# A change to a kernel

A Trainium2 kernel in raw Bass. Each change is traced through the code before it is run; then its result is given, and at the end why.

## The inputs

From the reference program:

~~~python
kernel_name = 'mk_conv_seq_d2_conv_nchw512_r4_376f6e'
~~~

The reference program's inputs, by name, type and shape:

~~~text
x: float32 [16, 128, 16, 16]
L0_conv_text_emb: float32 [192]
L0_conv_density_w: float32 [128]
L0_conv_density_b: float32 []
L0_conv_sparse_w: float32 [64, 128]
L0_conv_sparse_b: float32 [64]
L0_conv_text_w: float32 [64, 192]
L0_conv_text_b: float32 [64]
L0_conv_out_w: float32 [128, 64]
L0_conv_out_b: float32 [128]
L1_conv_Wq: float32 [16, 128]
L1_conv_bq: float32 [16]
L1_conv_Wk: float32 [16, 128]
L1_conv_bk: float32 [16]
L1_conv_Wv: float32 [128, 128]
L1_conv_bv: float32 [128]
L1_conv_gamma: float32 [1]
~~~

## The kernel

This version passes the check below.

~~~python
from contextlib import ExitStack
import concourse.bass as bass
from concourse import mybir
from concourse.alu_op_type import AluOpType as ALU
ACT = mybir.ActivationFunctionType
AX = mybir.AxisListType
F32 = mybir.dt.float32
BF16 = mybir.dt.bfloat16
U32 = mybir.dt.uint32
TOPK = 25
SIGMOID_IS_ONE = 16.635532
SIGMOID_IS_ZERO = -88.72284
TAKEN = -3.0e38
KEY_COPIES = [3, 2, 1]
def parameter_columns(C, E, T, D):
    widths = [("density_w", 1), ("density_b", 1), ("gamma", 1), ("bv", 1), ("out_b", 1), ("bqk", 1),
              ("wvT", C), ("wqkT", 2 * D), ("outwT", C), ("sparse_w", C), ("sparse_b", 1), ("text_b", 1),
              ("text_wT", 2 * E), ("emb", 2)]
    at, columns = 0, {}
    for name, width in widths:
        columns[name] = slice(at, at + width)
        at += width
    return columns, at
def sparse_fusion_attention(nc, x, params, E, T, D, out):
    B, C, H, W = x.shape
    HW = H * W
    QUAD = 32
    GB = 128 // QUAD
    G = B // GB
    PB = 2
    NP = B // PB
    JC = HW // 128
    NS = sum(KEY_COPIES)
    KP = NS * D
    STACK_DMAS = 2 * len(KEY_COPIES)
    STACK_LOADS = [[0, 1], [2, 3]]
    HB = B // 2
    VC = C + 1
    assert C == 128 and 2 * D == QUAD and B == G * GB and KP + QUAD == 128
    COLS, PAR_COLS = parameter_columns(C, E, T, D)
    PAR_EARLY = COLS["outwT"].start
    parts_dram = nc.dram_tensor("parts_dram", (3, D, 2, B, HW), BF16, kind="Internal").ap()
    part_write = parts_dram.rearrange("t d s b n -> t b (d s) n")
    part_read = parts_dram.rearrange("t d s b n -> s (t d) (b n)")
    x_view = x.rearrange("b c h w -> c b (h w)")
    out_view = out.rearrange("b c h w -> c b (h w)")
    with ExitStack() as ctx:
        def sb(name, shape, dt=F32):
            return ctx.enter_context(nc.sbuf_tensor(name, shape, dt))
        def sem(name):
            return ctx.enter_context(nc.semaphore(name))
        bank = [ctx.enter_context(nc.psum_tensor(f"bank{i}", [128, 512], F32)) for i in range(8)]
        def block_of(name, rows):
            return par[0:rows, COLS[name]]
        tok = sb("tok", [128, B, HW])
        fused = sb("fused", [128, B, HW])
        par = sb("par", [128, PAR_COLS])
        density_w_col, density_b_col = block_of("density_w", C), block_of("density_b", 128)
        gamma_col, bv_col, out_b_col = block_of("gamma", C), block_of("bv", C), block_of("out_b", C)
        bqk_col = block_of("bqk", 128)
        wvT_raw, wqkT, outwT = block_of("wvT", C), block_of("wqkT", C), block_of("outwT", E)
        sparse_rows = block_of("sparse_w", E)
        sparse_b_col, text_b_col = block_of("sparse_b", E), block_of("text_b", E)
        text_wT, emb_cols = block_of("text_wT", T // 2), block_of("emb", T // 2)
        wvT = sb("wvT", [C, C])
        gbv = sb("gbv", [C, 1])
        fuseT = sb("fuseT", [C, C])
        e_sum = sb("e_sum", [E, 1])
        c_col = sb("c_col", [C, 1])
        table_loader = sb("table_loader", [C, 1])
        dens_w = sb("dens_w", [C, 2, QUAD])
        ident = sb("ident", [128, 128])
        key_a = sb("key_a", [128, 2, HW])
        key_b = sb("key_b", [128, 2, HW])
        top8 = sb("top8", [128, 8])
        last8 = sb("last8", [128, 8])
        mask = sb("mask", [128, 2, HW], BF16)
        sel = sb("sel", [128, HB, 128], BF16)
        rem1 = sb("rem1", [128, 2, HW])
        parts = sb("parts", [128, G, 3, HW], BF16)
        q_stack = sb("q_stack", [128, B, HW], BF16)
        k_stack = sb("k_stack", [128, B, HW], BF16)
        val = sb("val", [128, B, JC, VC])
        neg_max = sb("neg_max", [128, 2, JC, QUAD], BF16)
        ident16 = sb("ident16", [128, 128], BF16)
        ew = sb("ew", [128, 2, JC, HW])
        rsum = sb("rsum", [128, 2, JC])
        att = sb("att", [128, 2, JC, C])
        MASK_BANK = [3, 4, 3, 4, 3, 4, 1, 2]
        x_in = [sem(f"x_in{i}") for i in range(NP)]
        par_in = [sem("par_in0"), sem("par_in1")]
        dens_w_zero = sem("dens_w_zero")
        dens_w_ready = sem("dens_w_ready")
        ident_zero = sem("ident_zero")
        ident_ready = sem("ident_ready")
        sel_zero = sem("sel_zero")
        const_ready = sem("const_ready")
        shift_const = sem("shift_const")
        wvT_ready = sem("wvT_ready")
        fuse_done = sem("fuse_done")
        fuse_ready = sem("fuse_ready")
        text_done = sem("text_done")
        text_ready = sem("text_ready")
        c_done = sem("c_done")
        c_ready = sem("c_ready")
        logits_done = sem("logits_done")
        keys_ready = sem("keys_ready")
        topk_step = sem("topk_step")
        mask_ready = sem("mask_ready")
        fused_done = sem("fused_done")
        fused_ready = sem("fused_ready")
        bcast_done = sem("bcast_done")
        tok_ready = sem("tok_ready")
        qk_done = sem("qk_done")
        qk_ready = sem("qk_ready")
        p0_ready = sem("p0_ready")
        r1_ready = sem("r1_ready")
        p1_ready = sem("p1_ready")
        p2_ready = sem("p2_ready")
        parts_out = [sem(f"parts_out{n}") for n in range(len(STACK_LOADS))]
        stack_in = [sem(f"stack_in{n}") for n in range(len(STACK_LOADS))]
        val_done = sem("val_done")
        val_ready = sem("val_ready")
        s_done = sem("s_done")
        max_ready = sem("max_ready")
        shift_done = sem("shift_done")
        shift_ready = sem("shift_ready")
        st_done = sem("st_done")
        ew_ready = sem("ew_ready")
        att_done = sem("att_done")
        rsum_ready = sem("rsum_ready")
        att_ready = sem("att_ready")
        back_done = sem("back_done")
        res_ready = sem("res_ready")
        stored = sem("stored")
        block = ctx.enter_context(nc.Block())
        @block.sync
        def _(sp):
            sp.dma_start(par[:, 0:PAR_EARLY], params[:, 0:PAR_EARLY]).then_inc(par_in[0], 16)
            for i in range(NP):
                sp.dma_start(tok[:, PB * i:PB * (i + 1), :],
                             x_view[:, PB * i:PB * (i + 1), :]).then_inc(x_in[i], 16)
                if i == 0:
                    sp.dma_start(par[:, PAR_EARLY:], params[:, PAR_EARLY:]).then_inc(par_in[1], 16)
            for n, groups in enumerate(STACK_LOADS):
                for g in groups:
                    for t, ready in enumerate((p0_ready, p1_ready, p2_ready)):
                        sp.wait_ge(ready, g + 1)
                        sp.dma_start(part_write[t, GB * g:GB * (g + 1)], parts[:, g, t, :]
                                     ).then_inc(parts_out[n], 16)
                sp.wait_ge(parts_out[n], 16 * 3 * len(groups))
                lo, hi = GB * groups[0], GB * (groups[-1] + 1)
                queries, keys = part_read[0, :, HW * lo:HW * hi], part_read[1, :, HW * lo:HW * hi]
                for part, copies in enumerate(KEY_COPIES):
                    first = D * sum(KEY_COPIES[:part])
                    rows = slice(first, first + D * copies)
                    sp.dma_start(q_stack[rows, lo:hi, :], queries[0:D * copies]).then_inc(stack_in[n], 16)
                    sp.dma_start(k_stack[rows, lo:hi, :],
                                 keys[D * part:D * (part + 1)].unsqueeze(0).to_broadcast(
                                     [copies, D, HW * (hi - lo)])).then_inc(stack_in[n], 16)
            def store(b):
                sp.wait_ge(res_ready, b + 1)
                sp.dma_start(out_view[:, b, :], tok[:, b, :]).then_inc(stored, 16)
            with sp.Fori(0, B - 2) as b:
                store(b)
            store(B - 2)
            store(B - 1)
            sp.wait_ge(stored, 16 * B)
        @block.gpsimd
        def _(pool):
            pool.memset(sel[:], 0.0).then_inc(sel_zero, 1)
            pool.wait_ge(sel_zero, 1)
            sel_view = sel[:].rearrange("p (g j) n -> p g j n", j=GB)
            pool.affine_select(out=sel_view, in_=sel_view, compare_op=ALU.not_equal, fill=1.0, base=0,
                               pattern=[[-1, 2], [-QUAD, GB], [0, 128]], channel_multiplier=1)
            pool.memset(val[:, :, :, C:VC], 1.0).then_inc(const_ready, 1)
            pool.memset(ident[:], 0.0).then_inc(ident_zero, 1)
            pool.wait_ge(ident_zero, 1)
            pool.affine_select(out=ident[:], in_=ident[:], compare_op=ALU.not_equal, fill=1.0, base=0,
                               pattern=[[-1, 128]], channel_multiplier=1).then_inc(ident_ready, 1)
            pool.wait_ge(ident_ready, 1)
            pool.tensor_copy(ident16[:], ident[:]).then_inc(shift_const, 1)
            pool.wait_ge(shift_const, 1)
            pool.memset(neg_max[:], 0.0).then_inc(shift_const, 1)
            pool.wait_ge(shift_const, 2)
            pool.memset(k_stack[KP:128], 1.0).then_inc(shift_const, 1)
            pool.wait_ge(shift_const, 3)
            for g in range(G):
                pool.wait_ge(p1_ready, g + 1)
                pool.tensor_tensor(parts[:, g, 2, :], rem1[:, g % 2, :], parts[:, g, 1, :], ALU.subtract
                                   ).then_inc(p2_ready, 1)
        @block.scalar
        def _(act):
            act.wait_ge(par_in[0], 16)
            act.activation(table_loader[:], gamma_col, ACT.Exp)
            act.wait_ge(c_done, 1)
            act.activation(c_col[:], bank[7][:, 0:1], ACT.Identity, bias=out_b_col).then_inc(c_ready, 1)
            act.wait_ge(c_ready, 1)
            def fused_out(i):
                act.wait_ge(fused_done, i + 1)
                act.activation(fused[:, PB * i:PB * (i + 1), :],
                               bank[1 + i % 2][:].rearrange("p (b n) -> p b n", b=PB),
                               ACT.Identity, bias=c_col[:]).then_inc(fused_ready, 1)
            def first_part(g):
                act.wait_ge(qk_done, g + 1)
                act.activation(parts[:, g, 0, :], bank[5 + g % 2][:, 0:HW], ACT.Identity, bias=bqk_col
                               ).then_inc(p0_ready, 1)
            def second_part(g):
                act.wait_ge(r1_ready, g + 1)
                act.copy(parts[:, g, 1, :], rem1[:, g % 2, :]).then_inc(p1_ready, 1)
            def val_out(i):
                act.wait_ge(val_done, i + 1)
                act.copy(val[:, PB * i:PB * (i + 1), :, 0:C],
                         bank[7 * (1 - i % 2)][:].rearrange("p (b j n) -> p b j n", b=PB, j=JC)
                         ).then_inc(val_ready, 1)
            for i in range(4):
                fused_out(i)
            first_part(0)
            fused_out(4)
            second_part(0)
            first_part(1)
            fused_out(5)
            second_part(1)
            fused_out(6)
            fused_out(7)
            act.wait_ge(const_ready, 1)
            for i in range(NP // 2):
                val_out(i)
            first_part(2)
            second_part(2)
            val_out(4)
            first_part(3)
            second_part(3)
            val_out(5)
            def exp_step(b, s, reused):
                act.wait_ge(st_done, b + 1)
                if reused:
                    act.wait_ge(att_done, b - 1)
                act.activation(ew[:, s], bank[3 + s][:].rearrange("p (j n) -> p j n", j=JC), ACT.Exp
                               ).then_inc(ew_ready, 1)
            def shift_out(b, s):
                act.wait_ge(shift_done, b + 1)
                act.copy(q_stack[KP:128, b, :], bank[1 + s][KP:128, 0:HW]).then_inc(shift_ready, 1)
            shift_out(0, 0)
            val_out(6)
            shift_out(1, 1)
            exp_step(0, 0, False)
            shift_out(2, 0)
            exp_step(1, 1, False)
            val_out(7)
            with act.Fori(1, B // 2 - 1) as i:
                for s in range(2):
                    shift_out(2 * i + s + 1, 1 - s)
                    exp_step(2 * i + s, s, True)
            shift_out(B - 1, 1)
            exp_step(B - 2, 0, True)
            exp_step(B - 1, 1, True)
        @block.vector
        def _(dve):
            steps = [0]
            def chain(ins):
                steps[0] += 1
                ins.then_inc(topk_step, 1)
                dve.wait_ge(topk_step, steps[0])
            dve.memset(dens_w[:], 0.0).then_inc(dens_w_zero, 1)
            dve.memset(last8[:], TAKEN)
            dve.wait_ge(dens_w_zero, 1)
            dve.wait_ge(par_in[0], 16)
            for g in range(2):
                last = dve.tensor_copy(dens_w[:, g, g:g + 1], density_w_col)
            last.then_inc(dens_w_ready, 1)
            dve.tensor_scalar(wvT[:], wvT_raw, gamma_col, None, ALU.mult)
            dve.tensor_tensor(gbv[:], bv_col, gamma_col, ALU.mult).then_inc(wvT_ready, 1)
            dve.wait_ge(par_in[1], 16)
            dve.wait_ge(text_done, 1)
            dve.tensor_scalar(e_sum[:], bank[7][0:E, 0:1], sparse_b_col, text_b_col, ALU.add, ALU.add
                              ).then_inc(text_ready, 1)
            dve.wait_ge(fuse_done, 1)
            dve.tensor_copy(fuseT[:], bank[6][:, 0:C]).then_inc(fuse_ready, 1)
            def token_step(i):
                pair = slice(PB * i, PB * (i + 1))
                dve.wait_ge(fused_ready, i + 1)
                dve.wait_ge(bcast_done, i + 1)
                dve.copy_predicated(tok[:, pair, :],
                                    bank[MASK_BANK[i]][:].rearrange("p (b n) -> p b n", b=PB).bitcast(U32),
                                    fused[:, pair, :]).then_inc(tok_ready, 1)
            def remainder(g):
                dve.wait_ge(p0_ready, g + 1)
                if g >= 2:
                    dve.wait_ge(p2_ready, g - 1)
                dve.scalar_tensor_tensor(out=rem1[:, g % 2, :], in0=bank[5 + g % 2][:, 0:HW],
                                         scalar=bqk_col, in1=parts[:, g, 0, :],
                                         op0=ALU.add, op1=ALU.subtract).then_inc(r1_ready, 1)
            def keys_out(h):
                dve.wait_ge(logits_done, h + 1)
                chain(dve.tensor_scalar(key_b[:, h], bank[5 * h][:, 0:HW], density_b_col, SIGMOID_IS_ONE,
                                        ALU.add, ALU.min))
                dve.tensor_scalar(key_a[:, h], key_b[:, h], SIGMOID_IS_ZERO, None, ALU.max
                                  ).then_inc(keys_ready, 1)
                dve.wait_ge(keys_ready, h + 1)
            def top_k_round(h, r):
                keys, free = (key_a, key_b) if r % 2 == 0 else (key_b, key_a)
                chain(dve.max(top8[:], keys[:, h]))
                chain(dve.match_replace(out=free[:, h], in_to_replace=top8[:], in_values=keys[:, h],
                                        imm_value=TAKEN))
            def top_k_last(h):
                chain(dve.max(top8[:], key_b[:, h]))
                chain(dve.tensor_copy(last8[:, 0:TOPK % 8], top8[:, 0:TOPK % 8]))
                chain(dve.match_replace(out=key_a[:, h], in_to_replace=last8[:], in_values=key_b[:, h],
                                        imm_value=TAKEN))
                dve.tensor_scalar(mask[:, h], key_a[:, h], TAKEN, None, ALU.is_equal
                                  ).then_inc(mask_ready, 1)
            assert TOPK // 8 == 3
            keys_out(0)
            for r in range(3):
                top_k_round(0, r)
            top_k_last(0)
            keys_out(1)
            for i in range(NP // 2):
                token_step(i)
            remainder(0)
            top_k_round(1, 0)
            remainder(1)
            top_k_round(1, 1)
            top_k_round(1, 2)
            top_k_last(1)
            for i in range(NP // 2, NP):
                token_step(i)
            remainder(2)
            remainder(3)
            def max_step(b, s):
                dve.wait_ge(s_done, b + 1)
                dve.tensor_reduce(neg_max[:, s, :, 0], bank[1 + s][:].rearrange("p (c n) -> p c n", c=JC),
                                  axis=AX.X, op=ALU.max, negate=True).then_inc(max_ready, 1)
            def norm_step(b, s):
                o = bank[5 + s][:].rearrange("p (c n) -> p c n", c=JC)
                dve.wait_ge(att_done, b + 1)
                dve.reciprocal(rsum[:, s, :], o[:, :, C]).then_inc(rsum_ready, 1)
                dve.wait_ge(rsum_ready, b + 1)
                dve.tensor_tensor(att[:, s], o[:, :, 0:C],
                                  rsum[:, s, :].unsqueeze(2).to_broadcast([128, JC, C]),
                                  ALU.mult).then_inc(att_ready, 1)
            def result_step(b, s):
                dve.wait_ge(back_done, b + 1)
                dve.scalar_tensor_tensor(out=tok[:, b, :], in0=bank[7 * (1 - s)][:, 0:HW],
                                         scalar=gbv[:], in1=tok[:, b, :],
                                         op0=ALU.add, op1=ALU.add).then_inc(res_ready, 1)
            dve.wait_ge(wvT_ready, 1)
            dve.wait_ge(shift_const, 3)
            for b in range(4):
                max_step(b, b % 2)
            norm_step(0, 0)
            max_step(4, 0)
            norm_step(1, 1)
            result_step(0, 0)
            with dve.Fori(1, B // 2 - 2) as i:
                for s in range(2):
                    max_step(2 * i + s + 3, 1 - s)
                    norm_step(2 * i + s, s)
                    result_step(2 * i + s - 1, 1 - s)
            for b in range(B - 4, B):
                if b + 3 < B:
                    max_step(b + 3, (b + 3) % 2)
                norm_step(b, b % 2)
                result_step(b - 1, (b - 1) % 2)
            result_step(B - 1, (B - 1) % 2)
        @block.tensor
        def _(pe):
            def density(g):
                for j in range(GB):
                    if j % PB == 0:
                        pe.wait_ge(x_in[(GB * g + j) // PB], 16)
                    last = pe.matmul(bank[5 * (g // 2)][QUAD * j:QUAD * (j + 1), 0:HW],
                                     dens_w[:, g % 2, :], tok[:, GB * g + j, :],
                                     start=g % 2 == 0, stop=g % 2 == 1)
                if g % 2 == 1:
                    last.then_inc(logits_done, 1)
            def fuse(i):
                if i >= 2:
                    pe.wait_ge(fused_ready, i - 1)
                pe.matmul(bank[1 + i % 2][:], fuseT[:],
                          tok[:, PB * i:PB * (i + 1), :].rearrange("p b n -> p (b n)"),
                          start=True, stop=True).then_inc(fused_done, 1)
            pe.wait_ge(dens_w_ready, 1)
            density(0)
            pe.wait_ge(par_in[1], 16)
            for t in range(2):
                last = pe.matmul(bank[7][0:E, 0:1], text_wT[:, E * t:E * (t + 1)], emb_cols[:, t:t + 1],
                                 start=t == 0, stop=t == 1)
            last.then_inc(text_done, 1)
            pe.matmul(bank[6][:, 0:C], sparse_rows, outwT, start=True, stop=True).then_inc(fuse_done, 1)
            density(1)
            pe.wait_ge(fuse_ready, 1)
            fuse(0)
            pe.wait_ge(text_ready, 1)
            pe.matmul(bank[7][:, 0:1], outwT, e_sum[:], start=True, stop=True).then_inc(c_done, 1)
            density(2)
            density(3)
            fuse(1)
            fuse(2)
            def broadcast(i):
                if i in (2, 3, 4, 5):
                    pe.wait_ge(tok_ready, i - 1)
                if i == 6:
                    pe.wait_ge(fused_ready, NP)
                for b in range(PB * i, PB * (i + 1)):
                    last = pe.matmul(bank[MASK_BANK[i]][:, HW * (b % PB):HW * (b % PB + 1)],
                                     sel[:, b % HB, :], mask[:, b // HB], start=True, stop=True)
                last.then_inc(bcast_done, 1)
            def project(g):
                if g == 0:
                    pe.wait_ge(keys_ready, 2)
                if g >= 2:
                    pe.wait_ge(r1_ready, g - 1)
                for j in range(GB):
                    if j % PB == 0:
                        pe.wait_ge(tok_ready, (GB * g + j) // PB + 1)
                    last = pe.matmul(bank[5 + g % 2][QUAD * j:QUAD * (j + 1), 0:HW], wqkT,
                                     tok[:, GB * g + j, :], start=True, stop=True)
                last.then_inc(qk_done, 1)
            def values(i):
                if i == 0:
                    pe.wait_ge(c_ready, 1)
                    pe.wait_ge(wvT_ready, 1)
                if i >= 2:
                    pe.wait_ge(val_ready, i - 1)
                for c in range(PB * JC):
                    last = pe.matmul(bank[7 * (1 - i % 2)][:, 128 * c:128 * (c + 1)],
                                     tok[:, PB * i + c // JC, 128 * (c % JC):128 * (c % JC + 1)],
                                     wvT[:], start=True, stop=True)
                last.then_inc(val_done, 1)
            pe.wait_ge(const_ready, 1)
            pe.wait_ge(mask_ready, 1)
            broadcast(0)
            broadcast(1)
            fuse(3)
            broadcast(2)
            project(0)
            broadcast(3)
            fuse(4)
            project(1)
            fuse(5)
            fuse(6)
            fuse(7)
            values(0)
            values(1)
            pe.wait_ge(mask_ready, 2)
            for i in range(NP // 2, NP):
                broadcast(i)
            values(2)
            values(3)
            project(2)
            values(4)
            project(3)
            values(5)
            def scores(b, s):
                for c in range(JC):
                    last = pe.matmul(bank[1 + s][:, HW * c:HW * (c + 1)],
                                     q_stack[0:KP, b, 128 * c:128 * (c + 1)], k_stack[0:KP, b, :],
                                     start=True, stop=True)
                last.then_inc(s_done, 1)
            def shift(b, s):
                pe.wait_ge(max_ready, b + 1)
                for c in range(JC):
                    last = pe.matmul(bank[1 + s][KP:128, 128 * c:128 * (c + 1)], neg_max[:, s, c, :],
                                     ident16[:], start=True, stop=True)
                last.then_inc(shift_done, 1)
            def scores_transposed(b, s, reused):
                pe.wait_ge(shift_ready, b + 1)
                if reused:
                    pe.wait_ge(ew_ready, b - 1)
                for c in range(JC):
                    last = pe.matmul(bank[3 + s][:, HW * c:HW * (c + 1)],
                                     k_stack[:, b, 128 * c:128 * (c + 1)], q_stack[:, b, :],
                                     start=True, stop=True)
                last.then_inc(st_done, 1)
            def attend(b, s, reused):
                pe.wait_ge(ew_ready, b + 1)
                if reused:
                    pe.wait_ge(att_ready, b - 1)
                for c in range(JC):
                    for j in range(JC):
                        last = pe.matmul(bank[5 + s][:, HW * c:HW * c + VC],
                                         ew[:, s, j, 128 * c:128 * (c + 1)], val[:, b, j, :],
                                         start=j == 0, stop=j == JC - 1)
                last.then_inc(att_done, 1)
            def back(b, s, reused):
                pe.wait_ge(att_ready, b + 1)
                if reused:
                    pe.wait_ge(res_ready, b - 1)
                for c in range(JC):
                    last = pe.transpose(bank[7 * (1 - s)][:, 128 * c:128 * (c + 1)], att[:, s, c, :],
                                        ident[:])
                last.then_inc(back_done, 1)
            def step(b, s):
                scores_transposed(b + 1, 1 - s, True)
                scores(b + 3, 1 - s)
                shift(b + 2, s)
                attend(b, s, True)
                back(b - 1, 1 - s, True)
            pe.wait_ge(stack_in[0], 16 * STACK_DMAS)
            pe.wait_ge(tok_ready, NP)
            pe.wait_ge(shift_const, 3)
            scores(0, 0)
            scores(1, 1)
            values(6)
            shift(0, 0)
            shift(1, 1)
            scores_transposed(0, 0, False)
            scores(2, 0)
            scores_transposed(1, 1, False)
            scores(3, 1)
            shift(2, 0)
            values(7)
            pe.wait_ge(r1_ready, G)
            pe.wait_ge(val_ready, NP - 2)
            attend(0, 0, False)
            scores_transposed(2, 0, True)
            scores(4, 0)
            shift(3, 1)
            attend(1, 1, False)
            pe.wait_ge(val_ready, NP)
            pe.wait_ge(ident_ready, 1)
            back(0, 0, False)
            with pe.Fori(1, HB // 2 - 2) as i:
                step(2 * i, 0)
                step(2 * i + 1, 1)
            step(HB - 4, 0)
            pe.wait_ge(stack_in[1], 16 * STACK_DMAS)
            step(HB - 3, 1)
            with pe.Fori(HB // 2 - 1, B // 2 - 2) as i:
                step(2 * i, 0)
                step(2 * i + 1, 1)
            step(B - 4, 0)
            for b in range(B - 3, B):
                if b + 1 < B:
                    scores_transposed(b + 1, (b + 1) % 2, True)
                if b + 2 < B:
                    shift(b + 2, b % 2)
                attend(b, b % 2, True)
                back(b - 1, (b - 1) % 2, True)
            back(B - 1, 1, True)
_OUTS = [((16, 128, 16, 16), 'float32')]
def kernel(x, L0_conv_text_emb, L0_conv_density_w, L0_conv_density_b, L0_conv_sparse_w, L0_conv_sparse_b,
           L0_conv_text_w, L0_conv_text_b, L0_conv_out_w, L0_conv_out_b, L1_conv_Wq, L1_conv_bq, L1_conv_Wk,
           L1_conv_bk, L1_conv_Wv, L1_conv_bv, L1_conv_gamma):
    import numpy as _np
    import concourse.bacc as _bacc
    from concourse import mybir as _mybir
    from concourse.bass_utils import run_bass_kernel_spmd as _run
    C, E, T, D = x.shape[1], L0_conv_sparse_w.shape[0], L0_conv_text_w.shape[1], L1_conv_Wq.shape[0]
    columns, width = parameter_columns(C, E, T, D)
    params = _np.zeros((128, width), _np.float32)
    a = _np.asarray
    params[:, columns["density_w"]] = a(L0_conv_density_w)[:, None]
    params[:, columns["density_b"]] = a(L0_conv_density_b)
    params[:, columns["gamma"]] = a(L1_conv_gamma)[0]
    params[:, columns["bv"]] = a(L1_conv_bv)[:, None]
    params[:, columns["out_b"]] = a(L0_conv_out_b)[:, None]
    for row in range(0, 128, 2 * D):
        params[row:row + 2 * D:2, columns["bqk"]] = a(L1_conv_bq)[:, None]
        params[row + 1:row + 2 * D:2, columns["bqk"]] = a(L1_conv_bk)[:, None]
    params[:, columns["wvT"]] = a(L1_conv_Wv).T
    first = columns["wqkT"].start
    params[:, first:first + 2 * D:2] = a(L1_conv_Wq).T
    params[:, first + 1:first + 2 * D:2] = a(L1_conv_Wk).T
    params[0:E, columns["outwT"]] = a(L0_conv_out_w).T
    params[0:E, columns["sparse_w"]] = a(L0_conv_sparse_w)
    params[0:E, columns["sparse_b"]] = a(L0_conv_sparse_b)[:, None]
    params[0:E, columns["text_b"]] = a(L0_conv_text_b)[:, None]
    for t in range(2):
        first = columns["text_wT"].start + E * t
        params[0:T // 2, first:first + E] = a(L0_conv_text_w)[:, T // 2 * t:T // 2 * (t + 1)].T
        params[0:T // 2, columns["emb"].start + t] = a(L0_conv_text_emb)[T // 2 * t:T // 2 * (t + 1)]
    nc = _bacc.Bacc("TRN2", target_bir_lowering=False, num_devices=1)
    arrays = {"in_x_dram": _np.ascontiguousarray(x), "in_params_dram": params}
    ins = [nc.dram_tensor(name, v.shape, _mybir.dt.from_np(v.dtype), kind="ExternalInput").ap()
           for name, v in arrays.items()]
    outs = [nc.dram_tensor(f"out_{i}_dram", shape, _mybir.dt.from_np(_np.dtype(dtype)), kind="ExternalOutput").ap()
            for i, (shape, dtype) in enumerate(_OUTS)]
    sparse_fusion_attention(nc, *ins, E, T, D, *outs)
    r = _run(nc, [arrays], core_ids=[0])
    got = tuple(r.results[0][f"out_{i}_dram"] for i in range(len(_OUTS)))
    return got[0]
~~~

## The check

Each version is built for the chip and then run in the instruction-level simulator with its race detector on. The run must end, and the outputs must be finite and agree with the reference within bounds. A version can fail by a data race, a semaphore race, a deadlock, NaN or inf, wrong values, a read of memory that it has not written, or a refusal by the build. The simulator fills memory that was never written with NaN and refuses most reads of bytes that still belong to an earlier tile. The race detector takes semaphore waits and drains, with what follows from them, as order. Queue order serves between TensorE's matmuls and transposes, except in the row-tile case below; on another engine it does not order a compute instruction's write after an earlier compute instruction's read, whatever the distance. It also counts as data races, when nothing orders them, two engines on one PSUM bank and 32-partition quadrant, reads included; two matmuls from different row tiles of one tiling mode into one bank and quadrant; and two Pool instructions in which different Q7 cores both read or both write the same 16 partitions, the cores being counted from each operand's start partition. A wait on an engine's compute instruction covers its earlier compute instructions. Most reads of SBUF or PSUM bytes last written under another tensor's name are refused, padding included.

## Change 1, to the kernel above

~~~diff
--- before.py
+++ after.py
@@ -86,6 +86,7 @@
         ew = sb("ew", [128, 2, JC, HW])
         rsum = sb("rsum", [128, 2, JC])
         att = sb("att", [128, 2, JC, C])
+        LAST_ATT_BANK, LAST_BACK_BANK = [bank[6], bank[1]], [bank[0], bank[2]]
         MASK_BANK = [3, 4, 3, 4, 3, 4, 1, 2]
         x_in = [sem(f"x_in{i}") for i in range(NP)]
         par_in = [sem("par_in0"), sem("par_in1")]
@@ -164,8 +165,11 @@
             with sp.Fori(0, B - 2) as b:
                 store(b)
             store(B - 2)
-            store(B - 1)
-            sp.wait_ge(stored, 16 * B)
+            for c in range(JC):
+                pixels = slice(128 * c, 128 * (c + 1))
+                sp.wait_ge(res_ready, B + c)
+                sp.dma_start(out_view[:, B - 1, pixels], tok[:, B - 1, pixels]).then_inc(stored, 16)
+            sp.wait_ge(stored, 16 * (B - 1 + JC))
         @block.gpsimd
         def _(pool):
             pool.memset(sel[:], 0.0).then_inc(sel_zero, 1)
@@ -332,18 +336,20 @@
                 dve.wait_ge(s_done, b + 1)
                 dve.tensor_reduce(neg_max[:, s, :, 0], bank[1 + s][:].rearrange("p (c n) -> p c n", c=JC),
                                   axis=AX.X, op=ALU.max, negate=True).then_inc(max_ready, 1)
-            def norm_step(b, s):
-                o = bank[5 + s][:].rearrange("p (c n) -> p c n", c=JC)
-                dve.wait_ge(att_done, b + 1)
-                dve.reciprocal(rsum[:, s, :], o[:, :, C]).then_inc(rsum_ready, 1)
-                dve.wait_ge(rsum_ready, b + 1)
-                dve.tensor_tensor(att[:, s], o[:, :, 0:C],
-                                  rsum[:, s, :].unsqueeze(2).to_broadcast([128, JC, C]),
+            def norm_step(b, s, c0=0, c1=JC, nth=None, o_bank=None):
+                nth = b if nth is None else nth
+                o = (o_bank or bank[5 + s])[:].rearrange("p (c n) -> p c n", c=JC)[:, c0:c1]
+                dve.wait_ge(att_done, nth + 1)
+                dve.reciprocal(rsum[:, s, c0:c1], o[:, :, C]).then_inc(rsum_ready, 1)
+                dve.wait_ge(rsum_ready, nth + 1)
+                dve.tensor_tensor(att[:, s, c0:c1], o[:, :, 0:C],
+                                  rsum[:, s, c0:c1].unsqueeze(2).to_broadcast([128, c1 - c0, C]),
                                   ALU.mult).then_inc(att_ready, 1)
-            def result_step(b, s):
-                dve.wait_ge(back_done, b + 1)
-                dve.scalar_tensor_tensor(out=tok[:, b, :], in0=bank[7 * (1 - s)][:, 0:HW],
-                                         scalar=gbv[:], in1=tok[:, b, :],
+            def result_step(b, s, c0=0, c1=JC, nth=None, back_bank=None):
+                pixels = slice(128 * c0, 128 * c1)
+                dve.wait_ge(back_done, (b if nth is None else nth) + 1)
+                dve.scalar_tensor_tensor(out=tok[:, b, pixels], in0=(back_bank or bank[7 * (1 - s)])[:, pixels],
+                                         scalar=gbv[:], in1=tok[:, b, pixels],
                                          op0=ALU.add, op1=ALU.add).then_inc(res_ready, 1)
             dve.wait_ge(wvT_ready, 1)
             dve.wait_ge(shift_const, 3)
@@ -358,12 +364,16 @@
                     max_step(2 * i + s + 3, 1 - s)
                     norm_step(2 * i + s, s)
                     result_step(2 * i + s - 1, 1 - s)
-            for b in range(B - 4, B):
+            for b in range(B - 4, B - 1):
                 if b + 3 < B:
                     max_step(b + 3, (b + 3) % 2)
                 norm_step(b, b % 2)
                 result_step(b - 1, (b - 1) % 2)
-            result_step(B - 1, (B - 1) % 2)
+            norm_step(B - 1, 1, 0, 1, B - 1, LAST_ATT_BANK[0])
+            result_step(B - 2, 0)
+            norm_step(B - 1, 1, 1, 2, B, LAST_ATT_BANK[1])
+            result_step(B - 1, 1, 0, 1, B - 1, LAST_BACK_BANK[0])
+            result_step(B - 1, 1, 1, 2, B, LAST_BACK_BANK[1])
         @block.tensor
         def _(pe):
             def density(g):
@@ -474,23 +484,23 @@
                                      k_stack[:, b, 128 * c:128 * (c + 1)], q_stack[:, b, :],
                                      start=True, stop=True)
                 last.then_inc(st_done, 1)
-            def attend(b, s, reused):
+            def attend(b, s, reused, c0=0, c1=JC, o_bank=None):
                 pe.wait_ge(ew_ready, b + 1)
                 if reused:
                     pe.wait_ge(att_ready, b - 1)
-                for c in range(JC):
+                for c in range(c0, c1):
                     for j in range(JC):
-                        last = pe.matmul(bank[5 + s][:, HW * c:HW * c + VC],
+                        last = pe.matmul((o_bank or bank[5 + s])[:, HW * c:HW * c + VC],
                                          ew[:, s, j, 128 * c:128 * (c + 1)], val[:, b, j, :],
                                          start=j == 0, stop=j == JC - 1)
                 last.then_inc(att_done, 1)
-            def back(b, s, reused):
-                pe.wait_ge(att_ready, b + 1)
+            def back(b, s, reused, c0=0, c1=JC, nth=None, back_bank=None):
+                pe.wait_ge(att_ready, (b if nth is None else nth) + 1)
                 if reused:
                     pe.wait_ge(res_ready, b - 1)
-                for c in range(JC):
-                    last = pe.transpose(bank[7 * (1 - s)][:, 128 * c:128 * (c + 1)], att[:, s, c, :],
-                                        ident[:])
+                for c in range(c0, c1):
+                    last = pe.transpose((back_bank or bank[7 * (1 - s)])[:, 128 * c:128 * (c + 1)],
+                                        att[:, s, c, :], ident[:])
                 last.then_inc(back_done, 1)
             def step(b, s):
                 scores_transposed(b + 1, 1 - s, True)
@@ -532,14 +542,17 @@
                 step(2 * i, 0)
                 step(2 * i + 1, 1)
             step(B - 4, 0)
-            for b in range(B - 3, B):
-                if b + 1 < B:
-                    scores_transposed(b + 1, (b + 1) % 2, True)
+            for b in range(B - 3, B - 1):
+                scores_transposed(b + 1, (b + 1) % 2, True)
                 if b + 2 < B:
                     shift(b + 2, b % 2)
                 attend(b, b % 2, True)
                 back(b - 1, (b - 1) % 2, True)
-            back(B - 1, 1, True)
+            attend(B - 1, 1, True, 0, 1, LAST_ATT_BANK[0])
+            back(B - 2, 0, True)
+            attend(B - 1, 1, True, 1, 2, LAST_ATT_BANK[1])
+            back(B - 1, 1, True, 0, 1, B - 1, LAST_BACK_BANK[0])
+            back(B - 1, 1, True, 1, 2, B, LAST_BACK_BANK[1])
 _OUTS = [((16, 128, 16, 16), 'float32')]
 def kernel(x, L0_conv_text_emb, L0_conv_density_w, L0_conv_density_b, L0_conv_sparse_w, L0_conv_sparse_b,
            L0_conv_text_w, L0_conv_text_b, L0_conv_out_w, L0_conv_out_b, L1_conv_Wq, L1_conv_bq, L1_conv_Wk,
~~~

### Trace

1. The hunks, in order.
 - Names: `LAST_ATT_BANK = [bank6, bank1]` and `LAST_BACK_BANK = [bank0, bank2]`.
 - sync: the store of image 15 splits into two 128-pixel DMAs, with waits on `res_ready` of `B + c` and a final `stored` total of `16 * (B - 1 + JC)`.
 - vector: `norm_step` and `result_step` take a column range, a count `nth` and a bank; buffers `rsum`, `att`, `tok`; semaphores `att_done`, `rsum_ready`, `att_ready`, `back_done`, `res_ready`.
 - vector tail: the loop stops at 14, then come norm 15 half 0, result 14, norm 15 half 1, result 15 half 0, result 15 half 1.
 - tensor: `attend` and `back` take a range and a bank; `back` also takes `nth`.
 - tensor tail: the loop covers 13 and 14, then attend 15 half 0, back 14, attend 15 half 1, back 15 half 0, back 15 half 1.

2. Default calls. HW = 256, JC = 2, B = 16. With `c0=0, c1=JC, nth=None`, `norm_step` waits `att_done` at b+1 and covers both halves, `pixels` is 0:256, and `back` waits `att_ready` at b+1. These equal the old forms, for the register-valued b inside `Fori` as well, since only `is None` is tested on `nth`. The expression `(o_bank or bank[5 + s])` yields a tensor handle either way, and indexing it by `[:]` or `[:, pixels]` is the form already used.

3. Removed loop trips. The old tensor loop ran 13, 14, 15. For 13 and 14, `b + 1 < B` always holds, so dropping that test is harmless. Trip 13 still issues `shift(15, 1)`; trip 14 has no shift. Old trip 15 had only attend 15 and back 14, both present in the new tail. On vector, `max_step(15)` is in trip 12, and trips 13 and 14 have none. Nothing is lost.

4. Semaphore values.
 - `att_done`: attends 0..14 give 15, then 16 and 17. Norm half 0 waits 15+1 = 16; half 1 waits 16+1 = 17.
 - `rsum_ready`: 15 from images 0..14, then 16 and 17, matching its waits.
 - `att_ready`: 16 after norm half 0, 17 after half 1. `back` 15 waits 16 and then 17.
 - `back_done`: 0..14 give 15, then 16 and 17. Result 14 waits 15; the halves wait 16 and 17.
 - `res_ready`: 15 after result 14, then 16 and 17; sync waits `B + c` = 16 and 17.
 - `stored`: 15 whole stores plus 2 gives 17 × 16 = 272; the final wait is 16 × 17.
 Each counter is raised by one engine's ordered stream, except `stored`, which is awaited only at its full total, so no partial count can mislead.

5. Can the tails lock? Tensor attend 15 half 0 needs `ew_ready` 16 and `att_ready` 14. ACT's `exp_step(15)` needs `st_done` 16, from trip 14's `scores_transposed(15)`, and `att_done` 14. Back 14 needs `att_ready` 15, given by vector trip 14. Attend half 1 then waits on nothing new. Back 15 half 0 needs norm half 0, which follows only attend half 0. Vector's result 14 needs back 14, already ahead of everything that depends on vector's later work. Norm half 1 needs attend half 1, which tensor issues before any wait for half 1. The chain is acyclic.

6. Attend half 0 writes bank 6, columns 0:129. The last reader was norm 13 on vector; `att_ready` ≥ 14 covers it. Norm half 0 reads `o[:, 0:1]`, values 0:128 and the sum at column 128, all written.

7. Does attend half 1 in bank 1 meet earlier users of that bank? It writes 256:385. Earlier users are `scores(14, 0)`, `max_step(14)`, `shift(14, 0)` and ACT's `shift_out(14, 0)`. `shift(14)` waited `max_ready` 15, so the vector read is over. `shift_out(14)` is issued in ACT's last `Fori` trip (i = 6, s = 1), ahead of `exp_step(15)`; attend waits `ew_ready` 16, and a wait on a compute instruction covers its engine's earlier compute instructions. No later score lands there. `start=j == 0` clears the bank's bits; the Trainium skill's PSUM page says this clears bits and not data, and no other group is open in bank 1. Norm half 1 takes index 1 of the rearranged bank, columns 256:512, element 128 being column 384: the columns written.

8. Back half 0 writes bank 0, 0:128. Its last vector reader is result 13; `reused` waits `res_ready` ≥ 14. Back half 1 writes bank 2, 128:256. Its past users are scores 15, `max_step(15)` (awaited by `shift(15)` at `max_ready` 16), and `shift_out(15, 1)`, before `exp_step(14)` on ACT and so under `ew_ready` 16. Result half 1 reads exactly bank 2 at 128:256.

9. Could two engines be in one bank at once? The PSUM page of the Trainium skill makes any such overlap a collision, even on disjoint columns, so each overlap matters. Norm half 0 reads bank 6 while tensor moves through bank 7 (back 14) and bank 1. Result 14 reads bank 7 while tensor writes bank 1 or bank 0. Norm half 1 reads bank 1 while back half 0 writes bank 0. Result half 0 reads bank 0 while back half 1 writes bank 2. ACT has finished bank 4 by `ew_ready` 16. All distinct; had both halves kept one bank they would have collided.

10. SBUF reuse. `rsum[:, 1, 0:1]` was last read by norm 13's multiply. The reciprocal waits `att_done` 16, whose attend waited `att_ready` 14, so the write after read is ordered. Half 1 follows likewise with 17. `att[:, 1]` was read by back 13, issued in tensor trip 14 before attend 15, so `att_done` 16 covers it. Norm half 1 writes `att[:, 1, 1]` while back half 0 reads `att[:, 1, 0]`: disjoint bytes.

11. Output. Result half 0 updates `tok[:, 15, 0:128]` and its DMA starts at `res_ready` 16; result half 1 touches 128:256 only, sent at 17. The halves tile the image, each row being 512 contiguous bytes.

12. Legality. `rsum[:, s, c0:c1].unsqueeze(2)` broadcasts to `[128, 1, C]`, matching `o`. Each result instruction has one PSUM tensor input, fp32 throughout, and all operands start at partition 0.

13. Weighing: counts, banks and reuse all close. The riskiest new access is attend half 1 into bank 1, closed by `pe.wait_ge(ew_ready, b + 1)` standing behind `shift_out(14)`. The forecast is a pass.

Verdict before the run: it passes the check (chance of passing: 95 in 100).

### Result

The version passed the check.

## Why change 1 passed

A near version failed with a data race:

~~~text
PsumBankConflict: PSUM bank conflict (core 0): PE WRITE(bank6) and the earlier DVE READ(bank6) both use PSUM bank 6, partitions 0-31, and nothing orders them: the earlier instruction is DVE instruction #105 and engine PE is only synchronized with DVE instructions through #103.
Prior Instruction I-460 : DVE Reciprocal wait:S[att_done]>=16 out=[dt.float32@rsum_set+2:[[4, 128], [1, 1]]] in=[dt.float32@bank6_set+128:[[512, 128], [256, 1]]]  update:S[rsum_ready]++1
[cut]
~~~

From that version to this one:

~~~diff
--- before.py
+++ after.py
@@ -87,4 +87,5 @@
         rsum = sb("rsum", [128, 2, JC])
         att = sb("att", [128, 2, JC, C])
+        LAST_ATT_BANK, LAST_BACK_BANK = [bank[6], bank[1]], [bank[0], bank[2]]
         MASK_BANK = [3, 4, 3, 4, 3, 4, 1, 2]
         x_in = [sem(f"x_in{i}") for i in range(NP)]
@@ -336,7 +337,7 @@
                 dve.tensor_reduce(neg_max[:, s, :, 0], bank[1 + s][:].rearrange("p (c n) -> p c n", c=JC),
                                   axis=AX.X, op=ALU.max, negate=True).then_inc(max_ready, 1)
-            def norm_step(b, s, c0=0, c1=JC, nth=None):
+            def norm_step(b, s, c0=0, c1=JC, nth=None, o_bank=None):
                 nth = b if nth is None else nth
-                o = bank[5 + s][:].rearrange("p (c n) -> p c n", c=JC)[:, c0:c1]
+                o = (o_bank or bank[5 + s])[:].rearrange("p (c n) -> p c n", c=JC)[:, c0:c1]
                 dve.wait_ge(att_done, nth + 1)
                 dve.reciprocal(rsum[:, s, c0:c1], o[:, :, C]).then_inc(rsum_ready, 1)
@@ -345,8 +346,8 @@
                                   rsum[:, s, c0:c1].unsqueeze(2).to_broadcast([128, c1 - c0, C]),
                                   ALU.mult).then_inc(att_ready, 1)
-            def result_step(b, s, c0=0, c1=JC, nth=None):
+            def result_step(b, s, c0=0, c1=JC, nth=None, back_bank=None):
                 pixels = slice(128 * c0, 128 * c1)
                 dve.wait_ge(back_done, (b if nth is None else nth) + 1)
-                dve.scalar_tensor_tensor(out=tok[:, b, pixels], in0=bank[7 * (1 - s)][:, pixels],
+                dve.scalar_tensor_tensor(out=tok[:, b, pixels], in0=(back_bank or bank[7 * (1 - s)])[:, pixels],
                                          scalar=gbv[:], in1=tok[:, b, pixels],
                                          op0=ALU.add, op1=ALU.add).then_inc(res_ready, 1)
@@ -369,9 +370,9 @@
                 norm_step(b, b % 2)
                 result_step(b - 1, (b - 1) % 2)
-            norm_step(B - 1, 1, 0, 1, B - 1)
+            norm_step(B - 1, 1, 0, 1, B - 1, LAST_ATT_BANK[0])
             result_step(B - 2, 0)
-            norm_step(B - 1, 1, 1, 2, B)
-            result_step(B - 1, 1, 0, 1, B - 1)
-            result_step(B - 1, 1, 1, 2, B)
+            norm_step(B - 1, 1, 1, 2, B, LAST_ATT_BANK[1])
+            result_step(B - 1, 1, 0, 1, B - 1, LAST_BACK_BANK[0])
+            result_step(B - 1, 1, 1, 2, B, LAST_BACK_BANK[1])
         @block.tensor
         def _(pe):
@@ -484,5 +485,5 @@
                                      start=True, stop=True)
                 last.then_inc(st_done, 1)
-            def attend(b, s, reused, c0=0, c1=JC):
+            def attend(b, s, reused, c0=0, c1=JC, o_bank=None):
                 pe.wait_ge(ew_ready, b + 1)
                 if reused:
@@ -490,15 +491,15 @@
                 for c in range(c0, c1):
                     for j in range(JC):
-                        last = pe.matmul(bank[5 + s][:, HW * c:HW * c + VC],
+                        last = pe.matmul((o_bank or bank[5 + s])[:, HW * c:HW * c + VC],
                                          ew[:, s, j, 128 * c:128 * (c + 1)], val[:, b, j, :],
                                          start=j == 0, stop=j == JC - 1)
                 last.then_inc(att_done, 1)
-            def back(b, s, reused, c0=0, c1=JC, nth=None):
+            def back(b, s, reused, c0=0, c1=JC, nth=None, back_bank=None):
                 pe.wait_ge(att_ready, (b if nth is None else nth) + 1)
                 if reused:
                     pe.wait_ge(res_ready, b - 1)
                 for c in range(c0, c1):
-                    last = pe.transpose(bank[7 * (1 - s)][:, 128 * c:128 * (c + 1)], att[:, s, c, :],
-                                        ident[:])
+                    last = pe.transpose((back_bank or bank[7 * (1 - s)])[:, 128 * c:128 * (c + 1)],
+                                        att[:, s, c, :], ident[:])
                 last.then_inc(back_done, 1)
             def step(b, s):
@@ -548,9 +549,9 @@
                 attend(b, b % 2, True)
                 back(b - 1, (b - 1) % 2, True)
-            attend(B - 1, 1, True, 0, 1)
+            attend(B - 1, 1, True, 0, 1, LAST_ATT_BANK[0])
             back(B - 2, 0, True)
-            attend(B - 1, 1, True, 1, 2)
-            back(B - 1, 1, True, 0, 1, B - 1)
-            back(B - 1, 1, True, 1, 2, B)
+            attend(B - 1, 1, True, 1, 2, LAST_ATT_BANK[1])
+            back(B - 1, 1, True, 0, 1, B - 1, LAST_BACK_BANK[0])
+            back(B - 1, 1, True, 1, 2, B, LAST_BACK_BANK[1])
 _OUTS = [((16, 128, 16, 16), 'float32')]
 def kernel(x, L0_conv_text_emb, L0_conv_density_w, L0_conv_density_b, L0_conv_sparse_w, L0_conv_sparse_b,
~~~

The riskiest place is the last image's attend, split so that TensorE writes half 1 while VectorE may still read half 0. In this version the halves sit in different banks: `LAST_ATT_BANK, LAST_BACK_BANK = [bank[6], bank[1]], [bank[0], bank[2]]`. `attend(B - 1, 1, True, 1, 2, LAST_ATT_BANK[1])` waits only `ew_ready` 16 and `att_ready` 14, neither of which follows norm half 0. Its target, bank 1, was last read by ACT's `shift_out(14, 0)`, which ACT issues before `exp_step(15)`; `ew_ready` 16 covers it.

The near version called `attend(B - 1, 1, True, 1, 2)`, so both halves went to `bank[5 + s]`, bank 6. Its message names exactly this: a PE write to bank6 against the DVE Reciprocal that waits `S[att_done]>=16` and reads element 128, the sum of half 0, with nothing ordering them. Disjoint columns do not help: the PSUM page makes bank and 32-partition quadrant the unit of collision, and the message applies the same unit.

The back halves likewise use banks 0 and 2. With both in bank 0, half 1's transpose, which waits `att_ready` 17, would not be ordered after result half 0's read; that pair is not run separately.

On a chip. No chip run of this version is shown, and a pass in the simulator leaves that open.

The trace in hindsight. Step 9 decided it: it set the halves' banks apart and stated that sharing one bank would have collided, which the near version's message shows for bank 6. Steps 7 and 8 close the moves into banks 1 and 2 through ACT's order and `ew_ready` 16. Recounted: `att_done`, `att_ready`, `back_done` and `res_ready` each end at 17, and `stored` at 272, as step 4 says. The pass settles the bank reuse in the simulator only.

To carry over. When a PSUM result is split so that one engine reads the first half while TensorE writes the second, check that the halves lie in different banks, and that each borrowed bank's last reader is behind a wait the writer already makes.
